# A change to a kernel

A Trainium2 kernel in raw Bass. Each change is traced through the code before it is run; then its result is given, and at the end why.

## The inputs

From the reference program:

~~~python
kernel_name = 'mk_adaln_ffn_d4_seqx_r8_c55d27'
~~~

The reference program's inputs, by name, type and shape:

~~~text
x: float32 [64, 32, 512]
itok_B_3_7: int32 [64]
itok_B_2_6: int32 [64]
itok_Bx16_0_63: int32 [64, 16]
itok_B_207_1644: int32 [64]
itok_B_0_30: int32 [64]
L0_cond_weight: float32 [8, 512, 512]
L0_ffn_gate_w: float32 [512, 8]
L0_ffn_up_w: float32 [512, 1024]
L0_ffn_down_w: float32 [1024, 512]
L0_ffn_fc1_w: float32 [512, 256]
L0_ffn_fc2_w: float32 [256, 512]
L0_ffn_expert_w: float32 [256, 256]
L0_ffn_ln_gamma: float32 [512]
L0_ffn_ln_beta: float32 [512]
L1_cond_W_gate: float32 [1376, 512]
L1_cond_W_up: float32 [1376, 512]
L1_cond_W_down: float32 [512, 1376]
L1_cond_A_gate: float32 [1, 16, 16, 512]
L1_cond_B_gate: float32 [1, 16, 1376, 16]
L1_cond_A_up: float32 [1, 16, 16, 512]
L1_cond_B_up: float32 [1, 16, 1376, 16]
L1_cond_A_down: float32 [1, 16, 16, 1376]
L1_cond_B_down: float32 [1, 16, 512, 16]
L1_ffn_W_base: float32 [512, 512]
L1_ffn_b_base: float32 [512]
L1_ffn_W_gate: float32 [8, 512]
L1_ffn_W_thr: float32 [1, 512]
L1_ffn_b_thr: float32 [1]
L1_ffn_A: float32 [8, 16, 512]
L1_ffn_B: float32 [8, 512, 16]
L2_cond_Wq: float32 [4096, 512]
L2_cond_Wk: float32 [1024, 512]
L2_cond_Wv: float32 [1024, 512]
L2_cond_Wo: float32 [512, 4096]
L2_cond_q_norm_w: float32 [128]
L2_cond_k_norm_w: float32 [128]
L2_cond_k_cache: float32 [64, 32, 8, 128]
L2_cond_v_cache: float32 [64, 32, 8, 128]
L2_ffn_W_base: float32 [512, 512]
L2_ffn_b_base: float32 [512]
L2_ffn_W_router: float32 [8, 512]
L2_ffn_A: float32 [8, 16, 512]
L2_ffn_B: float32 [8, 512, 16]
L3_cond_weights: float32 [32, 32, 32]
L3_ffn_W: float32 [512, 512]
L3_ffn_bias: float32 [512]
L3_ffn_A: float32 [16, 16, 512]
L3_ffn_Bf: float32 [16, 512, 16]
L3_ffn_coeffs: float32 [16]
L3_ffn_scales: float32 [16]
~~~

## The kernel

This version passes the check below. Parts that the changes do not touch are left out, as marked.

~~~python
from contextlib import ExitStack
import itertools
import numpy as np
import concourse.bass as bass
from concourse import mybir
F32 = mybir.dt.float32
F32R = mybir.dt.float32r
I32 = mybir.dt.int32
U32 = mybir.dt.uint32
ALU = mybir.AluOpType
ACT = mybir.ActivationFunctionType
AX = mybir.AxisListType.X
# ... lines 13 to 19 left out
class Stage:
# ... lines 21 to 24 left out
    def sb(self, name, shape, dt=F32):
        return self.mem.enter_context(self.nc.sbuf_tensor(f"{self.name}_{name}", shape, dt))
    def ps(self, name, shape):
        return self.mem.enter_context(self.nc.psum_tensor(f"{self.name}_{name}", shape, F32))
# ... lines 29 to 52 left out
    def landed(self, k, part=None):
        return self.sem(k), self.at(k, part)
# ... lines 55 to 86 left out
    def fetch(self, sp, k):
        if k >= self.raw.n:
            self.ready(sp, k - self.raw.n)
        sp.dma_start(self.view(k), self.tiles[k][2]).then_inc(self.raw.sem(k), 16)
# ... lines 91 to 103 left out
    def fetch(self, sp, t):
        z = t - self.first
        if z >= self.nat.n:
            sp.wait_ge(self.turned, z - self.nat.n + 1)
        sp.dma_start(self.nat[z][:, :], self.src[t * P:(t + 1) * P, :]).then_inc(self.nat.sem(z), 16)
# ... lines 109 to 326 left out
class Lead:
    def __init__(self, S, mem):
        def tile(name, shape, dt=F32R):
            return mem.enter_context(S["nc"].sbuf_tensor("lead_" + name, shape, dt))
# ... lines 331 to 919 left out
def l1_down(nc, A, S, before):
# ... lines 921 to 944 left out
    b_hi, b_lo, out_mm, copied = (st.sem(n) for n in ("b_hi", "b_lo", "out_mm", "copied"))
# ... lines 946 to 957 left out
    with nc.Block() as block:
        @block.sync
        def _(sp):
# ... lines 961 to 969 left out
            def fetch(cb, ks):
                for k in ks:
                    i = FT * cb + k
                    if k == (0 if cb else 2):
                        for n in range(2 * FT * cb + 18, 2 * FT * cb + 22):
                            sp.wait_ge(*before_a.landed(n))
                    if i >= 4:
                        sp.wait_ge(a_lo, i - 3)
                    sp.dma_start(raw[i][:, :], S["act"][k * P:(k + 1) * P, cb * D:(cb + 1) * D]).then_inc(raw.sem(i), 16)
            def stack_rows(c):
                if c >= 8:
                    return
                if c >= 2:
                    sp.wait_ge(b_lo, c - 1)
# ... lines 984 to 1076 left out
        def _(dve):
# ... lines 1078 to 1097 left out
            for cb in range(4):
                stack(2 * cb)
                stack(2 * cb + 1)
                for c in (2 * cb, 2 * cb + 1):
                    dve.wait_ge(b_hi, c + 1)
                    low_part(dve, sl(bd[c % 2], S_, S_), br[c][:, :]).then_inc(b_lo, 1)
# ... lines 1104 to 1129 left out
        def _(pe):
# ... lines 1131 to 1138 left out
            def outer(cb):
                pe.wait_ge(t_lo, 2 * cb + 2)
                pe.wait_ge(b_lo, 2 * cb + 2)
# ... lines 1142 to 1191 left out
    def fetch(self, sp):
        sp.dma_start(self.posi[:, :], self.A["seqcol"]).then_inc(self.posi_in, 16)
        sp.dma_start(self.pcol[:, :], self.A["pcol"]).then_inc(self.pcol_in, 16)
        sp.dma_start(self.invf[:, :], self.A["invf"]).then_inc(self.invf_in, 16)
        for n, (w, w_in) in zip("qk", self.ws):
            sp.dma_start(w[:, :], row_bc(self.A[f"{n}norm"], P)).then_inc(w_in, 16)
# ... lines 1198 to 1259 left out
    def fetch(self, sp):
        for i in (14, 15):
            sp.wait_ge(*self.stores.landed(i))
        for j, t in enumerate(self.tabs):
            for z in range(2):
                sp.dma_start(t[:, z, :, :].rearrange("p t d -> p (t d)"), self.src[j, z]).then_inc(self.come[j], 16)
# ... lines 1266 to 1308 left out
    def fetch(self, sp):
        sp.dma_start(self.jm[:, :], self.A["jmask"]).then_inc(self.jm_in, 16)
# ... lines 1311 to 1328 left out
class Fold:
    def __init__(self, st, A, S):
# ... lines 1331 to 1339 left out
        self.a_hi, self.a_lo, self.b_scaled, self.b_hi, self.b_lo = (st.sem(n) for n in ("a3_hi", "a3_lo", "b3_scaled", "b3_hi", "b3_lo"))
        self.fold_mm, self.folded, self.base_hi, self.base_lo = (st.sem(n) for n in ("fold_mm", "folded", "base3_hi", "base3_lo"))
        self.x_hi, self.x_lo = st.sem("x3_hi"), st.sem("x3_lo")
    def fetch(self, sp):
        A = self.A
        sp.dma_start(self.cf[:, :], A["coef"]).then_inc(self.cf_in, 16)
        sp.dma_start(self.sc[:, :], A["scal"]).then_inc(self.sc_in, 16)
        sp.dma_start(self.araw[:, :, :], rows_of(A["a3n"], 0, 2)).then_inc(self.a_in, 16)
        sp.dma_start(self.braw[:, :, :], rows_of(A["bt3"], 0, 2)).then_inc(self.b_in, 16)
# ... lines 1349 to 1375 left out
    def on_vector(self, dve, tt, banks):
# ... lines 1377 to 1383 left out
        if tt == 6:
            dve.wait_ge(self.b_hi, 1)
            low_part(dve, sl(self.b3, S_, S_, S_), self.braw[:, :, :]).then_inc(self.b_lo, 1)
# ... lines 1387 to 1400 left out
    def on_tensor(self, pe, tt, banks, weighed):
        k = tt - 11
        if 0 <= k < 4:
            if k == 0:
                pe.wait_ge(self.a_lo, 1)
                pe.wait_ge(self.b_lo, 1)
# ... lines 1407 to 1414 left out
def moe(nc, A, S, before, kind, Beside):
# ... lines 1416 to 1454 left out
    with nc.Block() as block:
        @block.sync
        def _(sp):
            def fetch(tt):
                if tt < NT:
                    if tt == 3 or tt % 4 == 0:
                        for n in range(tt // 4 * 4, tt // 4 * 4 + 4):
                            sp.wait_ge(*before_d.landed(n))
                    if tt >= 9:
                        sp.wait_ge(d_lo, tt - 8)
                    sp.dma_start(dr[tt - 3][:, :, :], rows_of(S["d"], 0, 4)[:, :, tt * P:(tt + 1) * P]).then_inc(dr.sem(tt - 3), 16)
# ... lines 1466 to 1493 left out
        def _(act):
            def parts(tt):
# ... lines 1496 to 1522 left out
            parts(3)
            lora(0)
            for tt in range(NT):
                parts(tt + 4)
# ... lines 1527 to 1530 left out
        def _(dve):
            steps = Chain(step)
            def parts(tt):
# ... lines 1534 to 1605 left out
            parts(3)
# ... lines 1607 to 1609 left out
            for tt in range(NT):
# ... lines 1611 to 1615 left out
                parts(tt + 4)
# ... lines 1617 to 1661 left out
def l2_qkv(nc, A, S, before):
    st = Stage(nc, "l2q")
    ident, _ = S["ident"]
    K0, (q0, q0_in), (kn0, kn0_in) = S["keys"], S["q0"], S["kn0"]
# ... lines 1666 to 1711 left out
    with nc.Block() as block:
# ... lines 1713 to 1798 left out
        def _(act):
# ... lines 1800 to 1823 left out
            def keys(i):
# ... lines 1825 to 1832 left out
            for n, (hg, tt) in enumerate(steps):
# ... lines 1834 to 1854 left out
                if hg == 7:
                    keys(tt)
            scale(N - 1)
            turned_parts(N - 2)
            keys(16)
            turned_parts(N - 1)
            keys(17)
        @block.vector
        def _(dve):
# ... lines 1864 to 1874 left out
            def keys(i):
# ... lines 1876 to 1881 left out
            for n, (hg, tt) in enumerate(steps):
# ... lines 1883 to 1905 left out
                if hg == 7:
                    keys(tt)
# ... lines 1908 to 1916 left out
            keys(16)
            turned_parts(N - 1)
            keys(17)
# ... lines 1920 to 1971 left out
def l2_attn(nc, A, S, before):
# ... lines 1973 to 1982 left out
    Kall, K0, (q0, q0_in), (kn0, kn0_in) = S["cache"], S["keys"], S["q0"], S["kn0"]
# ... lines 1984 to 2054 left out
    with nc.Block() as block:
        @block.sync
        def _(sp):
# ... lines 2058 to 2063 left out
            def fetch(g):
                half, b = divmod(g, NB)
                if b % 4 == 0:
                    if g:
                        sp.wait_ge(keyed, g)
                    sp.dma_start(kn0.rearrange("p h z x -> p h (z x)").bitcast(F32), S["kn"][half, b // 4]).then_inc(kr.sem(g // 4), 16)
                if g >= 2:
                    sp.wait_ge(score_mm, 4 * (g - 1))
                sp.dma_start(Qr[g][:, :, :, :].rearrange("p h z x -> p h (z x)").bitcast(F32), S["qT"][half, b]).then_inc(Qr.sem(g), 16)
# ... lines 2073 to 2086 left out
            for i in range(U + LV):
# ... lines 2088 to 2095 left out
                if sc is not None:
# ... lines 2097 to 2111 left out
                    if sc == U - 2:
                        sp.wait_ge(pages_v, copied_v(G - 1))
                        sp.wait_ge(pages_g, copied_g(G - 1))
                        for q, last in enumerate((NB // 4, 3 * NB // 4)):
                            for k in (last - 2, last - 1):
                                sp.wait_ge(*quads.landed(k))
                            S["parts"].fetch(sp, q)
# ... lines 2119 to 2316 left out
class Parts:
    def __init__(self, S, sems):
        self.ao, self.sems = S["ao"], sems
        self.bufs = [S["nc"].alloc_sbuf_tensor_at(f"part{i}", [P, 4096], F32, offset=S["cache_at"] + 16384 * i)[:, :] for i in range(4)]
        self.keys = []
        for p in range(7):
            halves, cols = ((p, h, n) for h in range(2) for n in range(2)), ((p, h, n) for n in range(2) for h in range(2))
            self.keys += cols if p in (0, 6) else halves
        self.number = {k: q for q, k in enumerate(self.keys)}
    def fetch(self, sp, q):
        p, h, n = self.keys[q]
        c = (1, 0, 5, 3, 4, 2, 6)[p]
        sp.dma_start(self.bufs[q % 4].rearrange("p (k x) -> p k x", k=8),
                     self.ao[h, 8 * n:8 * n + 8, :, c].rearrange("k p j x -> p k (j x)")).then_inc(self.sems[q % 4], 16)
    def landed(self, q):
        return self.sems[q % 4], 16 * (q // 4 + 1)
# ... lines 2333 to 2337 left out
    def landed(self, i):
        cb, m = divmod(i, 4)
        return self.sems[m // 2][cb // 2], 16
def l2_out(nc, A, S, before):
# ... lines 2342 to 2344 left out
    ahead, parts = S["ahead"], S["parts"]
# ... lines 2346 to 2359 left out
    raw_summed, w_hi, w_lo, b_hi, b_lo, out_mm = (st.sem(n) for n in ("raw_summed", "w_hi", "w_lo", "b_hi", "b_lo", "out_mm"))
# ... lines 2361 to 2364 left out
    before_q, before_c, uses, combine, store_combos = S["ao_stores"]
# ... lines 2366 to 2371 left out
            steps += [(p, k, (n,)) for n in range(2) for k in range(16)]
        else:
            steps += [(p, k, (0, 1)) for k in range(16)]
    N = len(steps)
    tile_at = list(itertools.accumulate((len(ns) for _, _, ns in steps), initial=0))
    sums_at = list(itertools.accumulate((sums_of[p] for p, _, _ in steps), initial=0))
    last_step = {}
    for s, (p, k, ns) in enumerate(steps):
        for n in ns:
            last_step[parts.number[p, k // 8, n]] = s
    ends = {max(s for s, z in enumerate(steps) if z[0] == p and n in z[2]): (p, n) for p in range(7) for n in range(2) if p in (0, 6)}
    ends.update({max(s for s, z in enumerate(steps) if z[0] == p): (p, None) for p in range(1, 6)})
    landings = [0] * N
    for s in range(8, N):
        landings[s] = (landings[s - NA] if s >= 8 + NA else 0) + (32 if steps[s][0] == 5 else 16)
    def raw_of(s):
        p, k, _ = steps[s]
        if s < 8:
            return early[:, s, :].unsqueeze(1)
        a, z = blocks_of[p] if p != 5 else (0, 2)
        return raws[(s - 8) % NA][:, 0:256 * (z - a)].rearrange("p (b n) -> p b n", b=z - a)
    def raw_ready(e, s):
        if s < 8:
            e.wait_ge(S["wo_in"], 16)
        elif sums_of[steps[s][0]]:
            e.wait_ge(raw_summed, sums_at[s + 1])
        else:
            e.wait_ge(raw_in[(s - 8) % NA], landings[s])
    def out(h, m, n, par):
        return o[h][:, m, n, :, par, :]
    def bank(c, m, n):
        return c[2 * n + m][:, :].rearrange("p (b s) -> p b s", s=32)
    def banks(n):
        return [(m, z) for z in ((0, 1) if n is None else (n,)) for m in range(2)]
    copies, sums = {}, {}
    for e, (p, n) in ends.items():
        for z, (m, c) in enumerate(banks(n)):
            if p in (0, 3):
                copies.setdefault(e + 1 + z // 2, []).append((p, m, c, e))
            else:
                sums.setdefault(e + 1 + z // 2, []).append((p, m, c, e))
            if p == 4:
                sums.setdefault(e + 3 + z // 2, []).append(("join", m, c, e))
                sums.setdefault(e + 5 + z // 2, []).append(("finish", m, c, e))
    with nc.Block() as block:
        @block.sync
        def _(sp):
            def raw(s):
                if 8 <= s < N:
                    p, k, _ = steps[s]
                    if s >= 8 + NA:
                        sp.wait_ge(w_lo, s - NA + 1)
                        if steps[s - NA][0] == 2:
                            sp.wait_ge(kept[steps[s - NA][1] % 4], 16 * (steps[s - NA][1] // 4 + 1))
                    if p == 5:
                        sp.dma_start(raw_of(s)[:, 0, :], A["wo4"][k, :, 0, :]).then_inc(raw_in[(s - 8) % NA], 16)
                        sp.dma_start(raw_of(s)[:, 1, :], S["wo_sum"][k]).then_inc(raw_in[(s - 8) % NA], 16)
                    else:
                        a, z = blocks_of[p]
                        sp.dma_start(raw_of(s), A["wo4"][k, :, a:z, :]).then_inc(raw_in[(s - 8) % NA], 16)
            def keep(s):
                p, k, _ = steps[s]
                if p == 2:
                    sp.wait_ge(raw_summed, sums_at[s + 1])
                    sp.dma_start(S["wo_sum"][k], raw_of(s)[:, 0, :]).then_inc(kept[k % 4], 16)
            def store(h, n):
                sp.dma_start(S["d"][256 * h:256 * h + 256, 1024 * n:1024 * n + 1024].rearrange("(m p) t -> p m t", m=2),
                             o[h][:, :, n, :, :, :].rearrange("p m b z s -> p m (b z s)")).then_inc(d_sems[h][n], 16)
            for s in range(8, 8 + NA):
                raw(s)
            parts.fetch(sp, 2)
            for k in (uses - 2, uses - 1):
                sp.wait_ge(*before_q.landed(k))
            parts.fetch(sp, 3)
            store_combos(sp, uses - 1)
            for s, (p, k, ns) in enumerate(steps):
                if s == 12:
                    sp.wait_ge(*before_c.landed(uses - 1))
                    blocks.fetch(sp)
                if s + 3 < N:
# ... lines 2452 to 2461 stand in the diff
                if s == 40:
                    before.clear(sp)
                if s == N - 28:
                    sp.wait_ge(y_added, 8)
                    store(0, 0)
                    store(0, 1)
                if s == N - 40:
                    sp.wait_ge(blocks.lo, 4)
                    for m in range(4):
                        fetch_base(sp, S, A, 2, m)
                if s == N - 12:
                    sp.wait_ge(finished, 4)
                    sp.wait_ge(x_added, 10)
                    store(1, 0)
                    for z in (*d_sems[0], d_sems[1][0]):
                        sp.wait_ge(z, 16)
                    for t in range(3):
                        sp.dma_start(dr[t][:, :].rearrange("p (k n) -> p k n", k=4),
                                     rows_of(S["d"], 0, 4)[:, :, t * P:(t + 1) * P]).then_inc(dr.sem(t), 16)
            sp.wait_ge(x_added, 12)
            store(1, 1)
        @block.gpsimd
        def _(pool):
            combine(pool, uses - 1)
            for s, (p, k, ns) in enumerate(steps):
                if sums_of[p]:
                    r = raw_of(s)
                    pool.wait_ge(raw_in[(s - 8) % NA], landings[s])
                    if p == 2:
                        pool.tensor_tensor(r[:, 0, :], r[:, 0, :], r[:, 1, :], ALU.add).then_inc(raw_summed, 1)
                        pool.wait_ge(raw_summed, sums_at[s] + 1)
                        pool.tensor_tensor(r[:, 0, :], r[:, 0, :], r[:, 2, :], ALU.subtract).then_inc(raw_summed, 1)
                    if p == 3:
                        pool.tensor_tensor(r[:, 0, :], r[:, 0, :], r[:, 1, :], ALU.add).then_inc(raw_summed, 1)
                    if p == 4:
                        pool.tensor_tensor(r[:, 0, :], r[:, 1, :], r[:, 0, :], ALU.subtract).then_inc(raw_summed, 1)
                    if p == 5:
                        pool.tensor_tensor(r[:, 0, :], r[:, 0, :], r[:, 1, :], ALU.subtract).then_inc(raw_summed, 1)
        @block.scalar
        def _(act):
            def high(s):
                if s < N:
                    p, k, ns = steps[s]
                    raw_ready(act, s)
                    if s >= 4:
                        act.wait_ge(out_mm, s - 3)
                    act.activation(wp[s % 4][0][:, :], raw_of(s)[:, 0, :], ACT.Copy).then_inc(w_hi, 1)
                    for z, n in enumerate(ns):
                        t = tile_at[s] + z
                        q = parts.number[p, k // 8, n]
                        act.wait_ge(*parts.landed(q))
                        if t >= 6:
                            act.wait_ge(out_mm, max(i for i in range(N) if tile_at[i] <= t - 6) + 1)
                        act.activation(bp[t % 6][0][:, :].rearrange("p (b s) -> p b s", s=32), parts.tile(q, k % 8), ACT.Copy).then_inc(b_hi, 1)
            def copy(p, m, n, e):
                act.wait_ge(out_mm, e + 1)
                if p == 0:
                    act.activation(out(0, m, n, 1), bank(X, m, n), ACT.Copy).then_inc(x_copied, 1)
                else:
                    act.activation(out(1, m, n, 1), bank(Y, m, n), ACT.Copy).then_inc(y_copied, 1)
            high(0)
# ... lines 2523 to 2528 stand in the diff
                    blocks.high(act, (s - 30) // 2)
                for z in copies.get(s, ()):
                    copy(*z)
                if s >= N - 3:
                    t = s - N + 3
                    act.wait_ge(*dr.landed(t))
                    act.activation(ahead.dT[t][0].rearrange("p k n -> p (k n)"), dr[t][:, :], ACT.Copy).then_inc(dr_hi, 1)
        @block.vector
        def _(dve):
            def low(s):
                if s < N:
                    p, k, ns = steps[s]
                    dve.wait_ge(w_hi, s + 1)
                    low_part(dve, sl(wp[s % 4], S_, S_), raw_of(s)[:, 0, :]).then_inc(w_lo, 1)
                    for z, n in enumerate(ns):
                        t = tile_at[s] + z
                        dve.wait_ge(b_hi, t + 1)
                        low_part(dve, [y[:, :].rearrange("p (b s) -> p b s", s=32) for y in bp[t % 6]],
                                 parts.tile(parts.number[p, k // 8, n], k % 8)).then_inc(b_lo, 1)
            def add(p, m, n, e):
                c11, c12, c21, c22 = out(0, m, n, 0), out(0, m, n, 1), out(1, m, n, 0), out(1, m, n, 1)
                at = 2 * n + m + 1
                dve.wait_ge(out_mm, e + 1)
                if p == 1:
                    dve.wait_ge(x_copied, at)
                    dve.tensor_tensor(c11, c12, bank(Y, m, n), ALU.add).then_inc(y_added, 1)
                elif p == 2:
                    dve.wait_ge(y_added, at)
                    dve.tensor_tensor(c12, c12, bank(X, m, n), ALU.add).then_inc(x_added, 1)
                elif p == 4:
                    dve.wait_ge(x_added, at)
                    dve.tensor_tensor(c21, c12, bank(X, m, n), ALU.add).then_inc(x_added, 1)
                elif p == "join":
                    dve.wait_ge(x_added, 4 + at)
                    dve.wait_ge(y_copied, at)
                    dve.tensor_tensor(c12, c12, c22, ALU.add).then_inc(joined, 1)
                elif p == "finish":
                    dve.wait_ge(joined, at)
                    dve.tensor_tensor(c22, c22, c21, ALU.add).then_inc(finished, 1)
                elif p == 5:
                    dve.wait_ge(joined, at)
                    dve.tensor_tensor(c12, c12, bank(Y, m, n), ALU.add).then_inc(y_added, 1)
                else:
                    dve.wait_ge(finished, at)
                    dve.tensor_tensor(c21, c21, bank(X, m, n), ALU.add).then_inc(x_added, 1)
            low(0)
            low(1)
            for s in range(N):
                low(s + 2)
                if s == 16:
                    w.low(dve, 0)
                if s in (28, 30, 32, 34):
                    blocks.mask(dve, (s - 28) // 2)
                if s in (31, 33, 35, 37):
                    blocks.low(dve, (s - 31) // 2)
                for z in sums.get(s, ()):
                    add(*z)
                if s >= N - 3:
                    t = s - N + 3
                    dve.wait_ge(dr_hi, t + 1)
                    low_part(dve, [z.rearrange("p k n -> p (k n)") for z in ahead.dT[t]], dr[t][:, :]).then_inc(dr_lo, 1)
            for z in sums[N]:
                add(*z)
        @block.tensor
        def _(pe):
            keep_busy(pe, Y[3][:, 0:P], ident[:, :], 14)
            for s, (p, k, ns) in enumerate(steps):
                pe.wait_ge(w_lo, s + 1)
                for z, n in enumerate(ns):
                    t = tile_at[s] + z
                    pe.wait_ge(b_lo, t + 1)
                    for m in range(2):
                        if k == 0:
                            at = 2 * n + m + 1
                            if p == 2:
                                pe.wait_ge(x_copied, at)
                            if p == 3:
                                pe.wait_ge(y_added, at)
                            if p == 4:
                                pe.wait_ge(x_added, at)
# ... lines 2609 to 2714 left out
def build(nc, A, out):
# ... lines 2716 to 2730 left out
    with outer:
# ... lines 2732 to 2736 left out
        S["stage"] = (outer.enter_context(nc.sbuf_tensor("stage", [P, 16, P], F32)),
                      [outer.enter_context(nc.semaphore(f"s_stage{i}")) for i in range(4)])
# ... lines 2739 to 2749 left out
        S["keys"] = stage.enter_context(nc.sbuf_tensor("keys", [P, 17, 2, P], F32R))
        S["ahead"] = Ahead(S["keys"][:, :, :, :].rearrange("p a z n -> p (a z n)"), 1)
# ... lines 2752 to 2758 left out
        for i, n in enumerate(("q0", "kn0")):
            S[n] = (S["head"][:, 1024 * i:1024 * i + 1024].rearrange("p (h z x) -> p h z x", h=4, z=2),
                    outer.enter_context(nc.semaphore(f"s_{n}")))
# ... lines 2762 to 2767 left out
        S["parts"] = Parts(S, [outer.enter_context(nc.semaphore(f"parts_in{i}")) for i in range(4)])
        st = l2_attn(nc, A, S, st)
        S["ahead"] = Ahead(S["keys"][:, :, :, :].rearrange("p a z n -> p (a z n)"), 2)
        with stage, ExitStack() as mid:
# ... lines 2772 to 2779 left out
            S["xn"] = Slots(None, "xn", 8, None, None, 2, [outer.enter_context(nc.semaphore(f"s_xn{i}")) for i in range(8)],
                            [mid.enter_context(nc.sbuf_tensor(f"xn{i}", [P, D], F32)) for i in range(8)])
# ... lines 2782 to 2857 left out
~~~

## The check

Each version is built for the chip and then run in the instruction-level simulator with its race detector on. The run must end, and the outputs must be finite and agree with the reference within bounds. A version can fail by a data race, a semaphore race, a deadlock, NaN or inf, wrong values, a read of memory that it has not written, or a refusal by the build. The simulator fills memory that was never written with NaN and refuses most reads of bytes that still belong to an earlier tile. The race detector takes semaphore waits and drains, with what follows from them, as order. Queue order serves between TensorE's matmuls and transposes, except in the row-tile case below; on another engine it does not order a compute instruction's write after an earlier compute instruction's read, whatever the distance. It also counts as data races, when nothing orders them, two engines on one PSUM bank and 32-partition quadrant, reads included; two matmuls from different row tiles of one tiling mode into one bank and quadrant; and two Pool instructions in which different Q7 cores both read or both write the same 16 partitions, the cores being counted from each operand's start partition. A wait on an engine's compute instruction covers its earlier compute instructions. Most reads of SBUF or PSUM bytes last written under another tensor's name are refused, padding included.

## Change 1, to the kernel above

~~~diff
--- before.py
+++ after.py
@@ -2452,10 +2452,6 @@
                     keep(s + 3)
                 if s >= 8:
                     raw(s + NA)
-                for q in range(len(parts.keys) - 4):
-                    if last_step[q] == s:
-                        sp.wait_ge(b_lo, tile_at[s + 1])
-                        parts.fetch(sp, q + 4)
                 if s == 12:
                     sp.wait_ge(w_lo, 8)
                     w.fetch(sp, 0)
@@ -2523,6 +2519,12 @@
             high(1)
             for s in range(N):
                 high(s + 2)
+                for q in range(len(parts.keys) - 4):
+                    if last_step[q] == s:
+                        act.wait_ge(b_lo, tile_at[s + 1])
+                        if q == 4:
+                            act.wait_ge(*before_c.landed(uses - 1))
+                        parts.fetch(act, q + 4)
                 if s == 16:
                     w.high(act, 0)
                 if s in (30, 32, 34, 36):
~~~

### Trace

1. Hunk 1 (sync): the loop that waited on `b_lo` and called `parts.fetch(sp, q + 4)` is removed. Hunk 2 (scalar): the same loop now stands after `high(s + 2)`, on `act`, with `act.wait_ge(*before_c.landed(uses - 1))` added when `q == 4`. Touched: the four `parts.bufs`, semaphores `parts_in0..3`, `b_lo`, the `before_c` semaphore, and DRAM `ao`.

2. Step numbers. Passes 0 and 6 take 32 steps each and passes 1 to 5 take 16 each, so N = 144. The part numbers are q 0..3 for pass 0, with `last_step` = 7, 15, 23, 31. Pass 1 is q 4..7 on steps 32..47, with `last_step` = 39, 39, 47, 47. Pass 5 is q 20..23, with last steps 103, 103, 111, 111. Pass 6 is q 24..27 on steps 112..143.

3. Can `act` block on its own fetch, since `high(s + 2)` comes first? At s=7 `high(9)` needs part 1; part 4 is needed only at step 32. At s=39 `high(41)` reads parts 6 and 7; part 8 is first read at step 48. At s=111 `high(113)` reads part 24, fetched at s=103, and part 26 waits for step 128. Every part is issued at least eight steps ahead.

4. Can the `b_lo` wait cycle? At s=39 it needs the low parts of step 39, which DVE issues in its iteration 37. Those need `b_hi` and `w_hi` from `high(39)`, issued by `act` at iteration 37. DVE additions before then wait on `out_mm` and `x_copied` from earlier act iterations (32, 33). No cycle appears.

5. Is the buffer overwrite ordered? Readers are the act copy (`b_hi`) and the DVE `low_part` (`b_lo`). `act.wait_ge(b_lo, tile_at[s + 1])` covers DVE, and DVE waited on `b_hi`, so the act read has completed as well. The semaphore of slot q % 4 had its previous value awaited by act before the new DMA. Both are closed.

6. Are the DRAM sources written? Parts 4..7 read column c=0. At s=7 act has waited for parts 0 and 1, whose DMAs sp issued after the quad-store waits. At s=15 `high(17)` has waited for part 2. At s=23 `high(25)` has waited for part 3, which sp issued after both `before_q` waits. From part 8 on, the new `before_c` wait stands ahead. That store is issued in `store_combos(sp, uses - 1)`, so sp's earlier waits follow from it. The DRAM reads look ordered, as they were on sp. An HWDGE copy may be issued from ACT, as the Trainium skill's DMA page states.

7. Who else touches the `before_c` semaphore? Sync runs `if s == 40: before.clear(sp)`. In the old code the only printed wait on `before_c` in this stage was sp's own at s == 12, ahead of the clear in program order. The new wait is on another engine, at act iteration 39. The body of `clear` and the creation of `before_c` are left out. The names and `S["ao_stores"]`, handed over from attention, point to a semaphore of the `before` stage.

8. Does anything order act's wait before that clear? In sp's iteration 40, `raw(40 + NA)` waits `w_lo >= (40 + NA) - NA + 1 = 41`. The 41st `w_lo` is `low(40)` on DVE, which waits `w_hi >= 41`, from act's `high(40)`. Act issues `high(40)` in iteration 38. The new wait comes in iteration 39, after `high(41)`. So `w_lo` 41 proves only that act has passed iteration 38's weight copy. `keep(43)` is pass 1 and does nothing. The removed sp wait on `b_lo` at s=39 would reach only step 39's tiles. Nothing in sp's path to the clear waits on `w_hi` 42 or on part 8.

9. Consequence: sp can reach the clear while act is still held in `high(41)`, for example by `out_mm` 38 or by raw data. Then act would wait on a zeroed semaphore that nothing raises. Even where timing lets act go first, clear and wait stand unordered.

10. Remaining: the later sp work at s = N-40 and N-12 has its own `blocks.lo`, `finished` and `x_added` waits, and `w_lo` still paces sp. The printed lines show no reliance on the removed `b_lo` wait there.

11. Weighing: buffer reuse, DRAM order and progress all close. The open place is the `before_c` wait on act at iteration 39 against sp's clear at iteration 40. It is structural, so a race detector should meet it on any schedule, provided the clear covers that semaphore, which the left-out lines would decide. The forecast is a semaphore race.

Verdict before the run: it fails with a semaphore race (chance of passing: 22 in 100).

### Result

The version deadlocked.

~~~text
DeadlockException: Deadlock detected!
simulate(): machine quiescent with 29 timeline(s) still parked — deadlock:
  core 0 I-71612: parked on SemWait { wait: SyncWait { sync_type: semaphore, id: 208, ant_name: Some("l2o_w_lo"), wait_mode: sem_ge_imm, wait_value: Some(43), wait_reg: None }, receive_overhead_ns: 0 }
  core 0 I-71898: parked on SemWait { wait: SyncWait { sync_type: semaphore, id: 198, ant_name: Some("l2o_wr6"), wait_mode: sem_ge_imm, wait_value: Some(96), wait_reg: None }, receive_overhead_ns: 35 }
  core 0 I-72355: parked on SemWait { wait: SyncWait { sync_type: semaphore, id: 230, ant_name: Some("l2a_combos0"), wait_mode: sem_ge_imm, wait_value: Some(1024), wait_reg: None }, receive_overhead_ns: 4 }
[cut]
~~~

## Trying a fix

Steps 7 to 9 found it. `l2a_combos0` at 1024 is act's added `before_c` wait, zeroed by `before.clear(sp)`; sp's `l2o_w_lo` 43 is `raw(42 + NA)`, past that clear. The repair must keep the store ordered before part 8 without act testing a cleared count.

~~~diff
--- before.py
+++ after.py
@@ -2523,6 +2523,4 @@
                     if last_step[q] == s:
                         act.wait_ge(b_lo, tile_at[s + 1])
-                        if q == 4:
-                            act.wait_ge(*before_c.landed(uses - 1))
                         parts.fetch(act, q + 4)
                 if s == 16:
~~~

sp waits for `before_c` at s == 12 and only then issues `raw(12 + NA)` and later loads. Before part 8, act has run `high(41)`, whose weights come from such a load, so the store is already ordered and the deleted wait was redundant. Fetches stay on act, and of the printed waits on `before_c` the clear faces only sp's. The remaining risk is a left-out reuse of a buffer or semaphore that leaned on sp's removed `b_lo` waits. Chance of passing: 86 in 100.

The patched version passed the check.

The run confirms that removing the two lines, the condition and the wait under it, ends the deadlock with act's fetches kept; the patched version was not run on a chip. The patch cures the fault, gives up no overlap and keeps all of the move. `NA` stands on a left-out line, so the forecast's claim that `high(41)` uses "such a load" is likely: it needs `NA` at most 29. The cause's "sp's `l2o_w_lo` 43" is likely too, as the tensor engine's step 42 waits for the same value. The body of `clear` is left out; that it zeroes `l2a_combos0` is inferred from sp having passed the same wait at s == 12 while act stays parked on it.

## Why change 1 failed

The deciding rule comes from the code: a wait for a count that is not raised again after a clear of its semaphore must be ordered before that clear. The passing kernel issued these fetches on sp, whose own `before_c` wait at s == 12 preceded the clear in program order. Not run on a chip, but the Trainium skill's architecture page says engines synchronize only through semaphores, so the same loss can hang a chip when the clear comes first.

The trace in hindsight. Steps 8 and 9 reached the cause. Step 11 went wrong: it assumed, without checking, that the unordered pair would be reported as a semaphore race "on any schedule" before the lost value stopped the run.

The printed waits showed how near the clear lies. DVE's iteration 38 raises `w_lo` to 41, freeing sp, while act must still finish `high(41)`. Continuing sp to s = 42 gives a wait for `w_lo` 43, which act can no longer supply, so the stop follows.

Step 6 accepted the added wait as the source of order from part 8 on. It did not ask whether act already had that order through the raw loads that sp issues after its own wait at s == 12. The patched version relies on that path.

Step 9 named `out_mm` 38 for `high(41)`. Its tiles 50 and 51 need `out_mm` 39, since `tile_at[38]` is 44, so act is held longer than stated. Step 4's "No cycle appears" holds for `b_lo` alone, yet a wait on a cleared semaphore needs no cycle to block. Step 4 also places DVE additions before iteration 37 and act copies at 32 and 33; by `sums` and `copies`, the first addition is at iteration 48, and the pass 0 copies are at act iterations 16 and 32. Its conclusion does not change.

To carry over. When a wait moves to another engine, find every clear of that semaphore and check that the clearing engine waits for something the moved wait precedes. If it does not, follow the schedule where the clear comes first through to the stall as well as naming the race.
